# Three-stage decoder over sixteen sequences, last stage on 128 routed tokens

A Trainium2 kernel in raw Bass, and a series of changes to it. Each change is traced through the code, then its result is given.

The kernel pipelines stages a, b and c over 16 batches of 256 tokens: `ORDER` lists the steps, the batch number, the stage's skew and the step's plus signs together give the round in which a step handles a batch, and each compute engine goes through its own steps in that order. Every engine has its own instruction stream, so data passes between engines only behind hand-written waits on `Signal` counts, most of them advancing by a fixed number per batch. Stage c normalises the tokens, ranks them by a router score and stores their rows to `token_rows`. It then gathers 128 selected rows by an indirect DMA and runs attention and a gated feed-forward on them. The sync engine loads inputs and stores rows and outputs, TensorE fills eight PSUM banks, and several SBUF buffers and banks are reused under different names within one batch.

## The inputs

The reference program's inputs, by name, type and shape:

~~~text
x: float32 [16, 256, 256]
ctx_1024: float32 [16, 256, 256]
L0_attn_w_attn: float32 [768, 256]
L0_attn_w_proj: float32 [256, 256]
L0_xattn_W_diff: float32 [256, 256]
L0_xattn_b_diff: float32 [256]
L0_xattn_ln_g: float32 [256]
L0_xattn_ln_b: float32 [256]
L0_xattn_W1: float32 [1024, 256]
L0_xattn_b1: float32 [1024]
L0_xattn_W2: float32 [256, 1024]
L0_xattn_b2: float32 [256]
L0_ffn_w_router: float32 [256]
L0_ffn_W_qkv: float32 [768, 256]
L0_ffn_W_out: float32 [256, 256]
L0_ffn_g1: float32 [256]
L0_ffn_g2: float32 [256]
L0_ffn_W1: float32 [682, 256]
L0_ffn_W2: float32 [682, 256]
L0_ffn_W3: float32 [256, 682]
~~~

## The kernel

This version passes the check below. Parts that the changes do not touch are left out, as marked.

~~~python
from contextlib import ExitStack
import numpy as np
import concourse.bass as bass
from concourse import mybir
F32 = mybir.dt.float32
F32R = mybir.dt.float32r
BF16 = mybir.dt.bfloat16
ALU = mybir.AluOpType
ACT = mybir.ActivationFunctionType
AX = mybir.AxisListType
B, T, D = 16, 256, 256
P = 128
TT = T // P
DC = D // P
NH, HD = 16, 16
R = 128
MLP = 1024
FF = 682
FFP = 768
FG = 342
LN_EPS, RMS_EPS, DEN_EPS, PROB_EPS = 1e-5, 1e-6, 1e-6, 1e-8
NEG = -3.0e38
LEAST = float(np.finfo(np.float32).tiny)
NRAW = 3
ROW = D * TT
W = 2 * D + 1
CONST = {}
_at = 0
for _name, _n in (("ident", P), ("iota", 1), ("even", 1), ("odd", 1), ("minus_half", TT), ("den_eps", 1),
                  ("tri_ones", P), ("head_block", P), ("tie_bound", TT * T), ("iota_row", P), ("token", TT)):
    CONST[_name] = slice(_at, _at + _n)
    _at += _n
NCONST = _at
EARLY = CONST["tri_ones"].start
ORDER = """
a_y+ c_w2 c_att+ b_up_1+ b_down_0+ b_up_2+ c_dput+ b_gelu_1+ a_yhi+ b_ghi_1+ a_mean c_o+ b_glo_1+ c_w3 c_w0
b_gelu_2+ a_done+ c_xo+ c_h2put+ c_h2sq+ c_h2lo+ b_mean b_ghi_2+ c_h2hi+ b_gelu_3+ a_proj+ b_glo_2+ a_normed b_ghi_3+
c_w4 c_h2tp+ b_glo_3+ c_gate_0+ b_normed b_kept+ b_o+ b_omean+ c_gate_1+ b_fb2+ a_kept+ b_frstd+ b_up_3+
b_down_1+ c_gu_0+ a_ylo+ c_h2rms+ c_hx+ c_gtlo_0+ a_rstd b_onormed+ b_down_2+ b_down_3+ c_gu_1+ b_tanhk b_rstd
c_tanh_0+ b_qb b_orstd+ c_tanh_1+ c_gu_2+ c_gthi_0+ c_gtp_0+ c_gtp_1+ c_ff_0+ a_tp b_done+ c_gthi_1+ a_thi c_gtlo_1+
c_mean c_rstd c_rms1 a_tlo c_y+ b_tanhq c_ff_1+ b_v b_pnorm b_vput c_normed a_q c_put+ a_k a_qout c_sbc
c_rscore a_kout b_diff a_val c_rank b_log b_dtp a_ktp a_phi_q a_phi_k c_sel c_idx c_idxput c_pick a_vput
b_vq b_rtp b_ratio a_csum b_sid b_dput a_kput a_kq a_mask b_rput c_hsc c_ht c_hput c_qk c_ob
a_sput c_qkput a_state a_den b_sexp c_score_0 c_max_0 c_exp_0 c_max_1 b_fput c_w5 a_dput b_fmean a_scput_0 a_scput_1 b_fd
c_v c_exp_1 c_vput c_w6 c_etput_0 a_scput_2 a_score_0 c_etp_0 c_score_1 a_scput_3 c_w7 c_w1 c_etp_1 c_max_2
c_etput_1 a_score_1 b_htp b_fnormed a_att_0 c_etp_2 c_exp_2 c_w8 a_scput_4 b_hhi c_max_3 b_hlo
a_scput_5 a_scput_6 c_dinv b_up_0 a_scput_7 c_exp_3 c_etput_2 c_etp_3 a_dinv c_dtp c_dbc c_etput_3 b_glo_0
b_gelu_0 b_ghi_0 c_w9 a_att_1
""".split()
SKEW = {"a": 0, "b": 1, "c": 2}
STEPS = [(name.rstrip("+"), SKEW[name[0]] + name.count("+")) for name in ORDER]
FIRST = STEPS[0][0]
WEIGHTS_AT = {(0, "c_w0"): 2, (0, "a_qout"): 1, (0, "c_w1"): 1, (1, "c_w2"): 1, (1, "c_w3"): 1, (1, "c_w4"): 2, (1, "c_w5"): 1, (1, "c_w6"): 1, (1, "c_w7"): 1, (1, "c_w8"): 1, (1, "c_w9"): 1}
WARM_AT = {}
WARM_START = 14
FILL = 1 + max(skew for _, skew in STEPS)
class Signal:
    def __init__(self, sem, per_row):
        self.sem, self.per_row = sem, per_row
    def __call__(self, b, k=None):
        return self.sem, b * self.per_row + (self.per_row if k is None else k)
def first(b):
    return isinstance(b, int) and b == 0
def final(b):
    return isinstance(b, int) and b == B - 1
def rounds(eng, steps, weights=None, warm=None):
    def one(i, outside=True):
        for name, skew in STEPS:
            if weights and outside and (i, name) in WEIGHTS_AT:
                weights(WEIGHTS_AT[i, name])
            if warm and outside and (i, name) in WARM_AT:
                warm(i, WARM_AT[i, name])
            if name in steps and not (outside and not 0 <= i - skew < B):
                steps[name](i - skew)
    for i in range(FILL):
# ... lines 76 to 80 left out
def decoder(nc, x, ctx_in, ctx_t, consts, vec_bc, vec_cols, w_a, w_proj, w_diff, w_1, w_2, w_cqk, w_cv, w_out, w_gu, w_3, token_rows, out):
    ctx = ExitStack()
    with ctx:
        def sb(name, shape, dt=F32):
            return ctx.enter_context(nc.sbuf_tensor(name, shape, dt))
        def sig(name, per_row=1):
            return Signal(ctx.enter_context(nc.semaphore(name)), per_row)
        const = sb("const", [P, NCONST])
        C = {n: const[:, s] for n, s in CONST.items()}
# ... lines 90 to 101 left out
        def pair(name, shape):
            return sb(name + "_hi", shape, F32R), sb(name + "_lo", shape, F32R)
# ... lines 104 to 122 left out
        A_MASKED = ((a_s1, a_s2, a_s3, a_e0), (a_s4, a_s1, a_s2, a_s3))
# ... lines 124 to 143 left out
        qb = sb("q_bias", [P, TT, D])
        rows = sb("norm_x2_rms", [P, TT, 2 * D + 4])
        c_norm, x2 = rows[:, :, 0:D], rows[:, :, D:2 * D]
        b_st = sb("b_st", [P, TT, 6])
        b_mv = sb("b_mv", [P, TT, 2])
        b_rs = sb("b_rs", [P, TT])
        f_st = sb("f_st", [P, TT, 6])
        f_mv = sb("f_mv", [P, TT, 2])
        f_rs = sb("f_rs", [P, TT])
        b_sum = sb("b_sum", [P, 2 * TT])
        b_scale = sb("b_scale", [P, 2 * TT])
        b_shift = sb("b_shift", [P, 2 * TT])
        b_z = sb("b_z", [P, TT])
        raw = sb("w_raw_or_stage_c", [P, NRAW, MLP])
        parts = [raw[:, n // 2, n % 2 * ROW:(n % 2 + 1) * ROW] for n in range(2 * NRAW)]
        y_out = parts[0][:, 0:D]
        c_hx = parts[0][:, D:2 * D]
        ob = parts[1].rearrange("p (t d) -> p t d", t=TT)
        c_e = parts[2:4]
        c_et23 = sb("c_et23", [P, 2, 512])
        c_et = [*parts[4:6], c_et23[:, 0, :], c_et23[:, 1, :]]
        sel = sb("select_by_token", [P, TT, R], BF16)
        index = sb("row_of_slot", [P, 1], mybir.dt.uint32)
        index_out = sb("row_of_slot_out", [P, 1], mybir.dt.uint32)
        batch_at = sb("first_row", [P, 1])
        picked = sb("picked_rows", [P, 2 * D + 4])
        x_sel, x2_sel, r1_sel = picked[:, 0:D], picked[:, D:2 * D], picked[:, 2 * D:W]
        c_hT = sb("c_hT", [P, DC, R])
        c_hs = pair("c_hs", [P, DC, R])
        cq = sb("c_q", [P, DC, R])
        ck = sb("c_k_by_parity", [P, DC, 2, R])
        cv = [sb("c_v_even", [P, D]), sb("c_v_odd", [P, D])]
        c_nmax = sb("c_nmax", [P, NH])
        c_rden = sb("c_rden_or_products", [P, D])
        tie = c_h = c_rden
        c_den = sb("c_den", [P, NH])
        c_rd = sb("c_rd", [P, NH])
        c_h2 = sb("c_h2", [P, D])
        act = raw[:, 2, 0:FFP]
        act_t = pair("gated_t", [P, FFP // P, R])
        c_st = sb("c_st", [P, TT, 6])
        c_mv = sb("c_mv", [P, TT, 2])
        c_rs = sb("c_rs", [P, TT])
        c_ms = sb("c_ms", [P, TT])
        c_r1 = rows[:, :, 2 * D]
        c_sc = sb("c_sc", [P, TT])
        c_rk = sb("c_rank_col", [P, TT])
        c_sq2 = sb("c_sq2", [P, 1])
        c_r2 = sb("c_rms2", [P, 1])
        c_r2h = sb("c_rms2_half", [P, 1])
        c_r2q = sb("c_rms2_square_half", [P, 1])
        bank = [ctx.enter_context(nc.psum_tensor(f"bank{n}", [P, 512], F32)) for n in range(8)]
        a0, a1, a2, b0, b1, c0, c1, c2 = bank
        A_SCORES = (a0, a1, a2, b1)
        loads = [
# ... lines 199 to 208 left out
        LOADS_A, LOADS_B = 3, 4
        FOLD = {LOADS_A + k: k for k in range(DC)}
# ... lines 211 to 233 left out
        b_fd, b_zinv, b_fput = sig("b_fd", TT), sig("b_zinv", TT), sig("b_fput", TT)
        b_fmean, b_frstd, b_fnormed, b_fb2, b_htp, b_hhi, b_hlo = (
            sig("b_fmean", 2 * TT), sig("b_frstd", 2), sig("b_fnormed", TT), sig("b_fb2"), sig("b_htp"),
            sig("b_hhi"), sig("b_hlo"))
        b_up, b_gelu, b_ghi, b_glo, b_down = sig("b_up", 4), sig("b_gelu", 8), sig("b_ghi", 4), sig("b_glo", 4), sig("b_down", 4)
        b_o, b_omean, b_orstd, b_onormed, b_done = (
            sig("b_o"), sig("b_omean", 2 * TT), sig("b_orstd", 2), sig("b_onormed", TT), sig("b_done", TT))
        c_mean, c_rstd, c_normed, c_rms1 = sig("c_mean", 2 * TT), sig("c_rstd", 2), sig("c_normed", TT), sig("c_rms1", 4)
        c_rscore, c_sbc, c_rank, c_sel, c_idx, c_idxput, c_next, c_ob = (
            sig("c_rscore", TT), sig("c_sbc"), sig("c_rank", TT), sig("c_sel", TT), sig("c_idx"), sig("c_idxput"),
            sig("c_next"), sig("c_ob"))
        rows_out, picked_in, y_stored, c_hsc, c_keep, c_hx_s = (
            sig("rows_stored", 16), sig("rows_picked", 16), sig("y_stored", 16), sig("c_hsc"), sig("c_keep"), sig("c_hx"))
        c_ht, c_hput, c_qk, c_v, c_qkput, c_vput = (
            sig("c_ht"), sig("c_hput"), sig("c_qk"), sig("c_v"), sig("c_qkput", 3), sig("c_vput", 2))
        c_score, c_max, c_exp, c_etp, c_etput, c_att = (
            sig("c_score", 2), sig("c_max", 4), sig("c_exp", 16), sig("c_etp", 4), sig("c_etput", 4), sig("c_att"))
        c_dinv, c_dtp, c_dbc, c_dput = sig("c_dinv"), sig("c_dtp"), sig("c_dbc"), sig("c_dput")
        c_o, c_xo, c_h2put, c_h2sq, c_h2rms, c_h2tp, c_h2hi, c_h2lo = (
            sig("c_o"), sig("c_xo"), sig("c_h2put"), sig("c_h2sq"), sig("c_h2rms", 4), sig("c_h2tp"), sig("c_h2hi"), sig("c_h2lo"))
        c_gu, c_tanh, c_gate, c_gtp, c_gthi, c_gtlo, c_ff, c_y = (
            sig("c_gu", 3), sig("c_tanh", 2), sig("c_gate", 4), sig("c_gtp", 2), sig("c_gthi", 2), sig("c_gtlo", 2),
            sig("c_ff"), sig("c_y"))
        passed = sig("passed")
        def rows_of(t):
            return t.rearrange("(b t p) d -> b p t d", b=B, p=P)
        x_rows, ctx_rows, ctx_t_rows, out_rows = rows_of(x), rows_of(ctx_in), rows_of(ctx_t), rows_of(out)
        token_rows_by_p = token_rows.rearrange("(t p) w -> p t w", p=P)
        block = ctx.enter_context(nc.Block())
        def named(*steps):
            return {f.__name__.rstrip("_"): f for f in steps}
        def flat(a):
            return a.rearrange("p a b -> p (a b)")
        def heads(a):
            return a.rearrange("p (h q) -> p h q", h=4)
        def parity(a, m):
            return a.rearrange("p (n m e) -> p n m e", m=2, e=HD)[:, :, m, :]
        GATE = ((c1, c2, 0, 3 * P), (c0, c1, 3 * P, FF - 3 * P))
        G_BANK = (c2, c0)
        @block.sync
        def _(sp):
            sp.dma_start(xin[:, :, :], x_rows[0]).then_inc(x_in.sem, 16)
            sp.dma_start(const[:, 0:EARLY], consts[:, 0:EARLY]).then_inc(const_in.sem, 16)
            for n in range(NRAW):
                if n == DC:
                    sp.dma_start(const[:, EARLY:NCONST], consts[:, EARLY:NCONST]).then_inc(const_rest.sem, 16)
# ... lines 280 to 288 left out
            def next_x(b):
                sp.wait_ge(*a_normed(b))
                sp.sem_inc(passed.sem, 1)
                sp.wait_ge(*a_kept(b))
                sp.sem_inc(passed.sem, 1)
                sp.dma_start(xin[:, :, :], x_rows[b + 1]).then_inc(x_in.sem, 16)
            def next_ctx(b):
                sp.wait_ge(*b_tanhk(b))
                sp.sem_inc(passed.sem, 1)
                sp.dma_start(qc[:, TT:2 * TT, :], ctx_rows[b + 1]).then_inc(ctx_in_s.sem, 16)
            def next_ctx_t(b):
                sp.wait_ge(*b_fd(b))
                sp.sem_inc(passed.sem, 1)
                sp.dma_start(b_f1[:, :, :], ctx_t_rows[b + 1]).then_inc(ctx_t_in.sem, 16)
            def store_rows(b):
                sp.wait_ge(*c_normed(b))
                sp.sem_inc(passed.sem, 1)
                sp.wait_ge(*c_rms1(b))
                sp.sem_inc(passed.sem, 1)
                if not first(b):
                    sp.wait_ge(*picked_in(b - 1))
                    sp.sem_inc(passed.sem, 1)
                sp.dma_start(token_rows_by_p, rows[:, :, 0:W]).then_inc(rows_out.sem, 16)
            def store(b):
                sp.wait_ge(*c_ob(b))
                sp.sem_inc(passed.sem, 1)
                sp.dma_start(out_rows[b], ob[:, :, :]).then_inc(out_done.sem, 16)
            next_x(0)
            next_ctx(0)
            next_ctx_t(0)
            next_x(1)
            with sp.Fori(2, B - 1) as i:
                next_ctx(i - 1)
                store_rows(i - 2)
                store(i - 2)
                next_ctx_t(i - 1)
                next_x(i)
            next_ctx(B - 2)
            store_rows(B - 3)
            store(B - 3)
            next_ctx_t(B - 2)
            for b in (B - 2, B - 1):
                store_rows(b)
                store(b)
            sp.wait_ge(*out_done(B - 1))
            sp.wait_ge(*y_stored(B - 1))
        @block.gpsimd
        def _(pool):
            nc.gpsimd.memset(ones_bf[:, :], 1.0).then_inc(ones_set.sem, 1)
            pool.wait_ge(const_in.sem, 16)
            add_bc = lambda out_, in_, vec: nc.gpsimd.tensor_tensor(
                out_, in_, vec.unsqueeze(1).broadcast_to([P, TT, D]), ALU.add)
            def power(b, source, in_, eps, out_, done):
                pool.wait_ge(*source(b))
                pool.sem_inc(passed.sem, 1)
                nc.gpsimd.tensor_scalar(out_, in_, eps, None, ALU.add).then_inc(done.sem, 1)
                pool.wait_ge(*done(b, 1))
                nc.gpsimd.tensor_tensor(out_, out_, C["minus_half"][:, 0:out_.shape[1]], ALU.pow).then_inc(done.sem, 1)
            def a_rstd_(b):
                power(b, a_mean, a_mv[:, :, 1], LN_EPS, a_rs[:, :], a_rstd)
            def a_kept_(b):
                if not first(b):
                    pool.wait_ge(*b_kept(b - 1))
                    pool.wait_ge(*b_normed(b - 1))
                pool.wait_ge(*x_in(b))
                pool.sem_inc(passed.sem, 1)
                nc.gpsimd.tensor_copy(x1[:, :, :], xin[:, :, :]).then_inc(a_kept.sem, 1)
            def low(out_, full, high, done):
# ... lines 357 to 362 left out
            def b_kept_(b):
                pool.wait_ge(*a_done(b))
                if not first(b):
                    pool.wait_ge(*c_ob(b - 1))
                    pool.wait_ge(*rows_out(b - 1))
                else:
                    pool.wait_ge(vec_in.sem, 48)
                add_bc(x2[:, :, :], x1[:, :, :], ln_b_bc).then_inc(b_kept.sem, 1)
            def b_qb_(b):
                pool.wait_ge(*b_normed(b))
                if not first(b):
                    pool.wait_ge(*b_o(b - 1))
                add_bc(qb[:, :, :], qc[:, 0:TT, :], b_diff_bc).then_inc(b_qb.sem, 1)
# ... lines 376 to 391 left out
            def c_rms1_(b):
                pool.wait_ge(*c_rstd(b))
                nc.gpsimd.tensor_tensor(c_ms[:, :], c_mv[:, :, 1], c_rs[:, :], ALU.mult).then_inc(c_rms1.sem, 1)
                pool.wait_ge(*c_rms1(b, 1))
                nc.gpsimd.tensor_tensor(c_ms[:, :], c_ms[:, :], c_rs[:, :], ALU.mult).then_inc(c_rms1.sem, 1)
                pool.wait_ge(*c_rms1(b, 2))
                pool.sem_inc(passed.sem, 1)
                nc.gpsimd.tensor_scalar(c_ms[:, :], c_ms[:, :], RMS_EPS, None, ALU.add).then_inc(c_rms1.sem, 1)
                pool.wait_ge(*c_rms1(b, 3))
                if not first(b):
                    pool.wait_ge(*rows_out(b - 1))
                nc.gpsimd.tensor_tensor(c_r1, c_ms[:, :], C["minus_half"], ALU.pow).then_inc(c_rms1.sem, 1)
            def c_ob_(b):
                pool.wait_ge(*c_normed(b))
                if not first(b):
                    pool.wait_ge(*out_done(b - 1))
                nc.gpsimd.tensor_tensor(ob[:, :, :], x2, c_norm, ALU.add).then_inc(c_ob.sem, 1)
            def c_pick_(b):
                pool.wait_ge(*c_idxput(b))
                pool.wait_ge(*rows_out(b))
                if not first(b):
                    pool.wait_ge(*c_hx_s(b - 1))
                    pool.wait_ge(*c_h2put(b - 1))
                pool.sem_inc(passed.sem, 1)
                nc.gpsimd.indirect_dma_start(
                    picked[:, 0:W], None, token_rows[:, :], bass.IndirectOffsetOnAxis(ap=index[:, 0:1], axis=0)) \
                    .then_inc(picked_in.sem, 16)
            def c_hx_(b):
                pool.wait_ge(*c_h2put(b))
                pool.wait_ge(*picked_in(b))
                if not first(b):
                    pool.wait_ge(*c_y(b - 1))
                nc.gpsimd.tensor_tensor(c_hx, c_h2[:, :], x2_sel, ALU.add).then_inc(c_hx_s.sem, 1)
            def c_put_(b):
                pool.wait_ge(*c_y(b))
                pool.wait_ge(*c_keep(b))
                pool.wait_ge(*out_done(b))
                pool.sem_inc(passed.sem, 1)
# ... lines 430 to 432 left out
            def c_h2rms_(b):
                pool.wait_ge(*c_h2sq(b))
                pool.sem_inc(passed.sem, 1)
                nc.gpsimd.tensor_scalar(c_r2[:, :], c_sq2[:, :], RMS_EPS, None, ALU.add).then_inc(c_h2rms.sem, 1)
                pool.wait_ge(*c_h2rms(b, 1))
                nc.gpsimd.tensor_tensor(c_r2[:, :], c_r2[:, :], C["minus_half"][:, 0:1], ALU.pow).then_inc(c_h2rms.sem, 1)
                pool.wait_ge(*c_h2rms(b, 2))
                pool.sem_inc(passed.sem, 1)
                nc.gpsimd.tensor_scalar(c_r2h[:, :], c_r2[:, :], 0.5, None, ALU.mult).then_inc(c_h2rms.sem, 1)
                pool.wait_ge(*c_h2rms(b, 3))
                nc.gpsimd.tensor_tensor(c_r2q[:, :], c_r2h[:, :], c_r2[:, :], ALU.mult).then_inc(c_h2rms.sem, 1)
# ... lines 444 to 446 left out
        def _(act_e):
# ... lines 448 to 529 left out
            def b_hhi_(b):
                act_e.wait_ge(*b_htp(b))
                copy(b_s0[0][:, :], b0[:, :], b_hhi)
            def gelu(j):
                def step(b):
                    act_e.wait_ge(*b_up(b, j + 1))
                    if j >= 2:
                        act_e.wait_ge(*b_glo(b, j - 1))
                    for n in range(2):
                        f = 2 * j + n
                        act_in(prob[:, 2 * (j % 2) + n, :], b0[:, n * T:(n + 1) * T], ACT.Gelu,
                               bias=b1p[:, f:f + 1]).then_inc(b_gelu.sem, 1)
                return step
            def gelu_hi(j):
                def step(b):
                    act_e.wait_ge(*b_gelu(b, 2 * j + 2))
                    if j >= 2:
                        act_e.wait_ge(*b_down(b, j - 1))
                    copy((b_s2, b_s1)[j % 2][0][:, :], flat(prob[:, 2 * (j % 2):2 * (j % 2) + 2, :]), b_ghi)
# ... lines 549 to 562 left out
                def step(b):
                    act_e.wait_ge(*c_max(b, g + 1))
                    if g >= 2:
                        act_e.wait_ge(*c_etp(b, g - 1))
                    if g == 0 and not first(b):
                        act_e.wait_ge(*c_dinv(b - 1))
                    for j, (c, m) in enumerate(((0, 0), (0, 1), (1, 0), (1, 1))):
                        n, head = 4 * g + j, c * NH // DC + 2 * g + m
                        act_in(c_e[g % 2][:, j * R:(j + 1) * R], (c1, c2)[g % 2][:, j * R:(j + 1) * R], ACT.Exp,
                               bias=c_nmax[:, n:n + 1], accum_out=c_den[:, head:head + 1]).then_inc(c_exp.sem, 1)
                return step
            def c_etput_(g):
                def step(b):
                    act_e.wait_ge(*c_etp(b, g + 1))
                    copy(c_et[g], c0[:, :], c_etput)
# ... lines 578 to 593 left out
                def step(b):
                    gate_bank, _, _, n = GATE[j]
                    act_e.wait_ge(*c_gu(b, j + 1))
                    if j == 0:
                        act_e.wait_ge(*c_h2rms(b, 3))
                    act_in(c_e[j][:, 0:n], gate_bank[:, 0:n], ACT.Tanh, scale=c_r2h[:, 0:1]).then_inc(c_tanh.sem, 1)
                return step
            def c_gthi_(j):
                def step(b):
                    act_e.wait_ge(*c_gtp(b, j + 1))
                    copy(flat(act_t[0][:, 3 * j:3 * j + 3, :]), G_BANK[j][:, 0:3 * P], c_gthi)
# ... lines 605 to 615 left out
        def _(dve):
# ... lines 617 to 629 left out
            def statistics(b, src, st, mv, mean):
                for t in range(TT):
                    nc.vector.bn_stats(st[:, t, :], src[:, t, :]).then_inc(mean.sem, 1)
                for t in range(TT):
                    dve.wait_ge(*mean(b, t + 1))
                    dve.sem_inc(passed.sem, 1)
                    nc.vector.bn_aggr(mv[:, t, :], st[:, t, :]).then_inc(mean.sem, 1)
            def normalise(b, dst, src, mv, rs, rstd, normed):
                dve.wait_ge(*rstd(b))
# ... lines 639 to 651 left out
            def a_tlo_(b):
                dve.wait_ge(*a_thi(b))
                low(flat(a_tr[1][:, :, :]), a0[:, :], flat(a_tr[0][:, :, :]), a_tlo)
                if first(b):
                    dve.wait_ge(const_rest.sem, 16)
                    nc.vector.tensor_copy(ident_bf[:, :], ident).then_inc(v_zero.sem, 1)
                    tt(mask_bf[:, :], tri, ident, ALU.subtract).then_inc(v_zero.sem, 1)
                    nc.vector.tensor_copy(iota_bf[:, :], C["iota_row"]).then_inc(v_zero.sem, 1)
                    nc.vector.tensor_copy(token_bf[:, :], C["token"]).then_inc(v_zero.sem, 1)
                    nc.vector.memset(batch_at[:, :], 0.0).then_inc(v_zero.sem, 1)
                    dve.wait_ge(v_zero.sem, 10)
                    ts(mask_bf[:, :], mask_bf[:, :], NEG, None, ALU.mult).then_inc(v_zero.sem, 1)
            def phi(out_, e, done):
                stt(out_, e, 1.0, out_, ALU.min, ALU.add).then_inc(done.sem, 1)
            def a_phi_q_(b):
                dve.wait_ge(*a_qout(b))
# ... lines 668 to 683 left out
            def a_dinv_(b):
                dve.wait_ge(*a_dput(b))
                nc.vector.reciprocal(a_e1[:, :], a_e1[:, :]).then_inc(a_dinv.sem, 1)
            def a_scput_(g):
                def step(b):
                    t, n = g // 4, g % 4
                    dve.wait_ge(*a_score(b, t + 1))
                    if g == 3:
                        dve.wait_ge(*a_den(b))
                    if g >= 5:
                        dve.wait_ge(*a_att(b, 1))
                    tt(heads(A_MASKED[t][n][:, :]), heads(A_SCORES[n][:, :]), tri.unsqueeze(1).broadcast_to([P, 4, P]),
                       ALU.mult).then_inc(a_scput.sem, 1)
# ... lines 697 to 701 left out
            def a_done_(b):
                dve.wait_ge(*a_proj(b))
                dve.wait_ge(*a_kept(b))
                tt(flat(x1[:, :, :]), flat(x1[:, :, :]), a1[:, :], ALU.add).then_inc(a_done.sem, 1)
            def b_mean_(b):
                dve.wait_ge(*a_done(b))
                if first(b):
                    dve.wait_ge(vec_in.sem, 48)
                    dve.wait_ge(b1_fold.sem, DC)
                    tt(b1p[:, :], b0[:, 0:MLP // P], b1_col, ALU.add).then_inc(b1_ready.sem, 1)
                if not first(b):
                    dve.wait_ge(*b_normed(b - 1))
# ... lines 714 to 719 left out
            def b_pnorm_(b):
                dve.wait_ge(*b_tanhk(b))
                dve.wait_ge(*b_tanhq(b))
                ts(b_scale[:, :], b_sum[:, :], (0.5 * D + PROB_EPS) / 0.499, None, ALU.add).then_inc(b_scale_s.sem, 1)
                dve.wait_ge(*b_scale_s(b, 1))
                nc.vector.reciprocal(b_scale[:, :], b_scale[:, :]).then_inc(b_scale_s.sem, 1)
                dve.wait_ge(*b_scale_s(b, 2))
                ts(b_shift[:, :], b_scale[:, :], 0.5 / 0.499, None, ALU.mult).then_inc(b_scale_s.sem, 1)
                dve.wait_ge(*b_scale_s(b))
                for s in range(2 * TT):
                    ts(prob[:, s, :], prob[:, s, :], b_scale[:, s:s + 1], b_shift[:, s:s + 1], ALU.mult, ALU.add) \
                        .then_inc(b_pnorm.sem, 1)
            def b_vq_(b):
                dve.wait_ge(*b_vput(b))
                dve.wait_ge(*b_qb(b))
                tt(flat(qb[:, :, :]), b1[:, :], flat(qb[:, :, :]), ALU.add).then_inc(b_vq.sem, 1)
            def b_diff_(b):
                dve.wait_ge(*b_pnorm(b))
# ... lines 738 to 744 left out
            def b_fput_(b):
                dve.wait_ge(*b_vq(b))
                for t, bk in enumerate((b1, b0)):
                    dve.wait_ge(*b_fd(b, t + 1))
                    nc.vector.reciprocal(b_z[:, t:t + 1], bk[:, D:D + 1]).then_inc(b_zinv.sem, 1)
                    dve.wait_ge(*b_zinv(b, t + 1))
                    stt(b_f0[:, t, :], bk[:, 0:D], b_z[:, t:t + 1], qb[:, t, :], ALU.mult, ALU.add) \
# ... lines 752 to 757 left out
            def b_hlo_(b):
                dve.wait_ge(*b_hhi(b))
                low(b_s0[1][:, :], b0[:, :], b_s0[0][:, :], b_hlo)
            def gelu_lo(j):
                def step(b):
                    hi, lo = (b_s2, b_s1)[j % 2]
                    dve.wait_ge(*b_ghi(b, j + 1))
                    low(lo[:, :], flat(prob[:, 2 * (j % 2):2 * (j % 2) + 2, :]), hi[:, :], b_glo)
                return step
            def b_o_(b):
                dve.wait_ge(*b_down(b))
                dve.wait_ge(*b_fb2(b))
                tt(flat(b_f0[:, :, :]), b1[:, :], flat(qb[:, :, :]), ALU.add).then_inc(b_o.sem, 1)
            def b_omean_(b):
                dve.wait_ge(*b_o(b))
# ... lines 773 to 778 left out
            def b_done_(b):
                dve.wait_ge(*b_orstd(b))
                dve.wait_ge(*b_kept(b))
                for t in range(TT):
                    dve.wait_ge(*b_onormed(b, t + 1))
                    stt(x2[:, t, :], b_f0[:, t, :], f_rs[:, t:t + 1], x2[:, t, :], ALU.mult, ALU.add) \
                        .then_inc(b_done.sem, 1)
            def c_mean_(b):
# ... lines 787 to 789 left out
                else:
                    dve.wait_ge(*c_normed(b - 1))
                    dve.wait_ge(*c_rms1(b - 1))
                statistics(b, x2, c_st, c_mv, c_mean)
            def c_normed_(b):
                if not first(b):
                    dve.wait_ge(*c_ob(b - 1))
                    dve.wait_ge(*rows_out(b - 1))
                normalise(b, c_norm, x2, c_mv, c_rs, c_rstd, c_normed)
            def c_rscore_(b):
                for t in range(TT):
                    dve.wait_ge(*c_normed(b, t + 1))
                    nc.vector.tensor_tensor_reduce(out=tie[:, :], in0=c_norm[:, t, :], in1=router_bc, scale=1.0,
                                                   scalar=0.0, op0=ALU.mult, op1=ALU.add,
                                                   accum_out=c_sc[:, t:t + 1]).then_inc(c_rscore.sem, 1)
                    dve.wait_ge(*c_rscore(b, t + 1))
            def c_rank_(b):
                dve.wait_ge(*c_sbc(b))
                for t in range(TT):
                    if t:
                        dve.wait_ge(*c_rank(b, t))
                    stt(tie[:, :], c0[:, 0:T], c_sc[:, t:t + 1], tie_bound[:, t, :], ALU.subtract, ALU.is_gt,
                        accum_out=c_rk[:, t:t + 1]).then_inc(c_rank.sem, 1)
            def c_sel_(b):
                if not first(b):
                    dve.wait_ge(*c_idx(b - 1))
                for t in range(TT):
                    dve.wait_ge(*c_rank(b, t + 1))
                    ts(sel[:, t, :], iota_bf[:, :], c_rk[:, t:t + 1], None, ALU.is_equal).then_inc(c_sel.sem, 1)
            def c_idxput_(b):
                dve.wait_ge(*c_idx(b))
                if not first(b):
                    dve.wait_ge(*picked_in(b - 1))
                nc.vector.tensor_copy(index[:, :], c0[:, T:T + 1]).then_inc(c_idxput.sem, 1)
            def c_hsc_(b):
                dve.wait_ge(*picked_in(b))
                ts(c_h[:, :], x_sel, r1_sel, None, ALU.mult).then_inc(c_hsc.sem, 1)
                if not first(b):
                    dve.wait_ge(*y_stored(b - 1))
                    dve.wait_ge(*c_next(b - 1))
                ts(index_out[:, :], index[:, :], batch_at[:, 0:1], None, ALU.add).then_inc(c_keep.sem, 1)
                dve.wait_ge(*c_keep(b))
                ts(batch_at[:, :], batch_at[:, :], float(T), None, ALU.add).then_inc(c_next.sem, 1)
            def c_max_(g):
                def step(b):
                    dve.wait_ge(*c_score(b, g // 2 + 1))
                    nc.vector.tensor_reduce(c_nmax[:, 4 * g:4 * g + 4], heads((c1, c2)[g % 2][:, :]), axis=AX.X,
                                            op=ALU.max, negate=True).then_inc(c_max.sem, 1)
                return step
            def c_dinv_(b):
                dve.wait_ge(*c_exp(b))
                nc.vector.reciprocal(c_rd[:, :], c_den[:, :]).then_inc(c_dinv.sem, 1)
            def c_o_(b):
                dve.wait_ge(*c_att(b))
                dve.wait_ge(*c_dput(b))
                tt(flat(c_hT[:, :, :]), c1[:, 0:D], c_rden[:, :], ALU.mult).then_inc(c_o.sem, 1)
            def c_h2put_(b):
                dve.wait_ge(*c_xo(b))
                tt(c_h2[:, :], c2[:, 0:D], x_sel, ALU.add).then_inc(c_h2put.sem, 1)
            def c_h2lo_(b):
                dve.wait_ge(*c_h2hi(b))
                low(flat(c_hs[1][:, :, :]), c0[:, 0:D], flat(c_hs[0][:, :, :]), c_h2lo)
            def c_gate_(j):
                def step(b):
                    gate_bank, up_bank, at, n = GATE[j]
                    half = c_e[j][:, 0:n]
                    dve.wait_ge(*c_tanh(b, j + 1))
                    stt(half, half, 1.0, gate_bank[:, 0:n], ALU.add, ALU.mult).then_inc(c_gate.sem, 1)
                    dve.wait_ge(*c_gate(b, 2 * j + 1))
                    if j:
                        dve.wait_ge(*c_gu(b))
                    else:
                        dve.wait_ge(*c_h2rms(b))
                    stt(act[:, at:at + n], half, c_r2q[:, 0:1], up_bank[:, 0:n], ALU.mult, ALU.mult) \
                        .then_inc(c_gate.sem, 1)
                return step
            def c_gtlo_(j):
                def step(b):
                    dve.wait_ge(*c_gthi(b, j + 1))
                    low(flat(act_t[1][:, 3 * j:3 * j + 3, :]), G_BANK[j][:, 0:3 * P],
                        flat(act_t[0][:, 3 * j:3 * j + 3, :]), c_gtlo)
                return step
            def c_y_(b):
                dve.wait_ge(*c_ff(b))
                dve.wait_ge(*c_hx_s(b))
                if not first(b):
                    dve.wait_ge(*y_stored(b - 1))
                tt(y_out, c1[:, 0:D], c_hx, ALU.add).then_inc(c_y.sem, 1)
            for buf in (*vM, *cv):
                nc.vector.memset(buf[:], 0.0).then_inc(v_zero.sem, 1)
            nc.vector.memset(vp[:, :, D:D + 1], -1.0).then_inc(v_zero.sem, 1)
            dve.wait_ge(v_zero.sem, 5)
            dve.wait_ge(const_in.sem, 16)
# ... lines 883 to 892 left out
        def _(pe):
            mm = nc.tensor.matmul
            PASSES = ((0, 0), (0, 1), (1, 0))
            HIGH_LEFT, LOW_LEFT = ((0, 0), (0, 1)), ((1, 0),)
            HIGH_RIGHT, LOW_RIGHT = ((0, 0), (1, 0)), ((0, 1),)
# ... lines 898 to 970 left out
            GROUP = ((0, 0), (0, 1), (1, 0), (1, 1))
            def a_score_(t):
                def step(b):
                    if t == 0:
                        pe.wait_ge(*a_mask(b))
                        pe.wait_ge(*a_dput(b))
                        pe.wait_ge(*a_kput(b))
                        pe.wait_ge(*a_sput(b))
                        if not first(b):
                            pe.wait_ge(*b_fput(b - 1))
                    else:
                        pe.wait_ge(*a_scput(b, 4))
                    for c in range(DC):
                        for n in range(4):
                            r = 32 * n
                            last = mm(A_SCORES[n][:, 2 * c * P:2 * (c + 1) * P], kT[r:r + 32, c, t * P:(t + 1) * P],
                                       qM[r:r + 32, c, t, :, :].rearrange("p m q -> p (m q)"), start=True, stop=True)
                    last.then_inc(a_score.sem, 1)
                return step
            def a_att_(t):
                def step(b):
                    if t == 0:
                        pe.wait_ge(*a_vput(b))
                        pe.wait_ge(*a_scput(b, 5))
                    else:
                        for c in range(DC):
                            mm(a0[:, c * T + P:(c + 1) * T], state[:, c * P:(c + 1) * P], qT[:, c, P:2 * P],
                               start=c == 0, stop=False, skip_group_check=True)
                        pe.wait_ge(*a_scput(b))
                    for j, (c, m) in enumerate(GROUP):
                        for n in range(4):
                            r = 32 * n
                            last = mm(a0[r:r + 32, c * T + t * P:c * T + (t + 1) * P],
                                       vM[m][:, t, c * P + r:c * P + r + 32],
                                       A_MASKED[t][n][:, j * P:(j + 1) * P], start=t == 0 and m == 0,
                                       stop=m == 1, skip_group_check=True)
                    last.then_inc(a_att.sem, 1)
# ... lines 1008 to 1065 left out
            def b_htp_(b):
                pe.wait_ge(*b_fnormed(b))
                transposes(b0, prob, DC, TT).then_inc(b_htp.sem, 1)
            def mlp_up(j):
                def step(b):
                    if j == 0:
                        weights(b, LOADS_A + LOADS_B)
                        pe.wait_ge(*b_hhi(b))
                        pe.wait_ge(*b_hlo(b))
                    else:
                        pe.wait_ge(*b_gelu(b, 2 * j))
                    args = ([b0[:, n * T:(n + 1) * T] for n in range(2)],
                            lambda n, p, k: w1[p][:, k, (2 * j + n) * P:(2 * j + n + 1) * P],
                            lambda n, p, k: b_s0[p][:, k * T:(k + 1) * T], DC)
                    some_passes(HIGH_RIGHT + LOW_RIGHT, *args, begin=True, end=True).then_inc(b_up.sem, 1)
                return step
            def mlp_down(j):
                def step(b):
                    part = (b_s2, b_s1)[j % 2]
                    if j == 0:
                        pe.wait_ge(*b_fput(b))
                        if not final(b):
                            pe.wait_ge(*a_scput(b + 1))
                    args = ([b1[:, t * D:(t + 1) * D] for t in range(TT)],
                            lambda t, p, n: part[p][:, n * T + t * P:n * T + (t + 1) * P],
                            lambda t, p, n: w2[p][:, 2 * j + n, :], 2)
                    pe.wait_ge(*b_ghi(b, j + 1))
                    some_passes(HIGH_LEFT, *args, begin=j == 0)
                    pe.wait_ge(*b_glo(b, j + 1))
                    last = some_passes(LOW_LEFT, *args, end=j == 3)
                    last.then_inc(b_down.sem, 1)
# ... lines 1097 to 1109 left out
            def c_ht_(b):
                pe.wait_ge(*c_hsc(b))
                pe.wait_ge(*c_idxput(b))
                for c in range(DC):
                    last = nc.tensor.transpose(c0[:, c * R:(c + 1) * R], c_h[:, c * P:(c + 1) * P], ident)
# ... lines 1115 to 1132 left out
                def step(b):
                    if p == 0:
                        pe.wait_ge(*c_qkput(b))
                        if not first(b):
                            pe.wait_ge(*c_y(b - 1))
                    else:
                        pe.wait_ge(*c_exp(b, 8))
                    for bk in (c1, c2):
                        mm(heads(bk[:, :]), ident_bf[:, :], mask_bf[:, :].unsqueeze(1).broadcast_to([P, 4, P]),
                           start=True, stop=False, skip_group_check=True)
                    for c in range(DC):
                        for n, bk in ((2 * p, c1), (2 * p + 1, c2)):
                            r = 32 * n
                            last = mm(bk[:, 2 * c * R:2 * (c + 1) * R], cq[r:r + 32, c, :],
                                      ck[r:r + 32, c, :, :].rearrange("p m k -> p (m k)"), start=False, stop=True,
                                      skip_group_check=True)
                    last.then_inc(c_score.sem, 1)
                return step
            def c_etp_(g):
                def step(b):
                    pe.wait_ge(*c_exp(b, 4 * g + 4))
                    if g == 0:
                        pe.wait_ge(*c_vput(b))
                    else:
                        pe.wait_ge(*c_etput(b, g))
                    for j in range(4):
                        last = nc.tensor.transpose(c0[:, j * R:(j + 1) * R], c_e[g % 2][:, j * R:(j + 1) * R], ident)
                    last.then_inc(c_etp.sem, 1)
# ... lines 1161 to 1187 left out
            GATE_ARGS = [(bk[:, 0:GATE[0][3]], lambda p, k: c_hs[p][:, k, :],
# ... lines 1189 to 1207 left out
            def c_gu_1_(b):
                gate_product(c0, 0, 1).then_inc(c_gu.sem, 1)
            def c_gu_2_(b):
                pe.wait_ge(*c_gate(b, 1))
                gate_product(c1, 1, 1).then_inc(c_gu.sem, 1)
            def c_gtp_(j):
                def step(b):
                    pe.wait_ge(*c_gate(b, 2 * j + 2))
                    for f in range(3):
                        at = (3 * j + f) * P
                        last = nc.tensor.transpose(G_BANK[j][:, f * R:(f + 1) * R], act[:, at:at + P], ident)
                    last.then_inc(c_gtp.sem, 1)
                return step
            def c_ff_(j):
                def step(b):
                    pe.wait_ge(*c_gthi(b, j + 1))
                    if j == 0:
                        pe.wait_ge(*c_gate(b))
                    for a, (p, q) in enumerate(HIGH_LEFT + LOW_LEFT):
                        if a == 2:
                            pe.wait_ge(*c_gtlo(b, j + 1))
                        for k in range(3 * j, 3 * j + 3):
                            last = mm(c1[:, 0:D], act_t[p][:, k, :], w3[q][:, k, :], start=j == 0 and a == 0 and k == 0,
                                      stop=j == 1 and a == 2 and k == 5, skip_group_check=True)
                    if j:
                        last.then_inc(c_ff.sem, 1)
# ... lines 1234 to 1248 left out
def constants():
# ... lines 1250 to 1258 left out
    c[:, CONST["iota"]] = p[:, None]
    c[:, CONST["iota_row"]] = p[None]
    even = (p // HD % 2 == 0).astype(np.float32)[:, None]
    c[:, CONST["even"]], c[:, CONST["odd"]] = even, 1 - even
    c[:, CONST["minus_half"]] = -0.5
    c[:, CONST["den_eps"]] = DEN_EPS
    return c
def kernel(**inputs):
# ... lines 1267 to 1269 left out
    def by_input(w, n_in):
        return np.ascontiguousarray(w.T.reshape(n_in, P, w.shape[0]).transpose(1, 0, 2))
    def column(v):
        return v.reshape(-1, P).T
# ... lines 1274 to 1278 left out
    arrays = {
        "x": a["x"].reshape(B * T, D),
        "ctx": a["ctx_1024"].reshape(B * T, D),
        "ctx_t": np.ascontiguousarray(a["ctx_1024"].transpose(0, 2, 1)).reshape(B * D, T),
        "consts": constants(),
        "vec_bc": np.ascontiguousarray(np.broadcast_to(np.stack(by_row)[None], (P, 5, D))),
        "vec_cols": np.ascontiguousarray(np.concatenate([column(v) for v in by_col], 1)),
        "w_a": by_input(a["L0_attn_w_attn"], DC),
        "w_proj": by_input(a["L0_attn_w_proj"], DC).reshape(P, -1),
        "w_diff": by_input(a["L0_xattn_W_diff"], DC),
        "w_1": by_input(a["L0_xattn_W1"], DC),
        "w_2": by_input(a["L0_xattn_W2"], MLP // P),
        "w_cqk": by_input(a["L0_ffn_W_qkv"][:2 * D], DC),
        "w_cv": by_input(a["L0_ffn_W_qkv"][2 * D:], DC),
        "w_out": by_input(a["L0_ffn_W_out"], DC),
        "w_gu": by_input(gu, DC),
        "w_3": by_input(w3, FFP // P),
    }
    nc = bacc.Bacc("TRN2", target_bir_lowering=False, num_devices=1)
    args = [nc.dram_tensor(f"in_{k}", v.shape, F32, kind="ExternalInput").ap() for k, v in arrays.items()]
    out = nc.dram_tensor("out_0", (B * T, D), F32, kind="ExternalOutput").ap()
    token_rows = nc.dram_tensor("token_rows", (T, W), F32, kind="Internal").ap()
    decoder(nc, *args, token_rows, out)
    r = run_bass_kernel_spmd(nc, [{f"in_{k}": v for k, v in arrays.items()}], core_ids=[0])
    return r.results[0]["out_0"].reshape(B, T, D)
~~~

## The check

Each version is built for the chip and then run in the instruction-level simulator with its race detector on. The run must end, and the outputs must be finite and agree with the reference within bounds. A version can fail by a data race (a PSUM bank conflict among them), a semaphore race, a deadlock, NaN or inf, wrong values, a read of memory that it has not written, or a refusal by the build. The simulator fills memory that was never written with NaN and refuses most reads of bytes that still belong to an earlier tile.

## Change 1, to the kernel above

~~~diff
--- before.py
+++ after.py
@@ -168,6 +168,7 @@
         batch_at = sb("first_row", [P, 1])
         picked = sb("picked_rows", [P, 2 * D + 4])
         x_sel, x2_sel, r1_sel = picked[:, 0:D], picked[:, D:2 * D], picked[:, 2 * D:W]
+        c_h = sb("c_h_by_slot", [P, D])
         c_hT = sb("c_hT", [P, DC, R])
         c_hs = pair("c_hs", [P, DC, R])
         cq = sb("c_q", [P, DC, R])
@@ -175,7 +176,7 @@
         cv = [sb("c_v_even", [P, D]), sb("c_v_odd", [P, D])]
         c_nmax = sb("c_nmax", [P, NH])
         c_rden = sb("c_rden_or_products", [P, D])
-        tie = c_h = c_rden
+        tie = c_rden
         c_den = sb("c_den", [P, NH])
         c_rd = sb("c_rd", [P, NH])
         c_h2 = sb("c_h2", [P, D])
@@ -258,7 +259,7 @@
         def rows_of(t):
             return t.rearrange("(b t p) d -> b p t d", b=B, p=P)
         x_rows, ctx_rows, ctx_t_rows, out_rows = rows_of(x), rows_of(ctx_in), rows_of(ctx_t), rows_of(out)
-        token_rows_by_p = token_rows.rearrange("(t p) w -> p t w", p=P)
+        token_rows_of = rows_of(token_rows)
         block = ctx.enter_context(nc.Block())
         def named(*steps):
             return {f.__name__.rstrip("_"): f for f in steps}
@@ -305,10 +306,7 @@
                 sp.sem_inc(passed.sem, 1)
                 sp.wait_ge(*c_rms1(b))
                 sp.sem_inc(passed.sem, 1)
-                if not first(b):
-                    sp.wait_ge(*picked_in(b - 1))
-                    sp.sem_inc(passed.sem, 1)
-                sp.dma_start(token_rows_by_p, rows[:, :, 0:W]).then_inc(rows_out.sem, 16)
+                sp.dma_start(token_rows_of[b], rows[:, :, 0:W]).then_inc(rows_out.sem, 16)
             def store(b):
                 sp.wait_ge(*c_ob(b))
                 sp.sem_inc(passed.sem, 1)
@@ -819,17 +817,17 @@
             def c_idxput_(b):
                 dve.wait_ge(*c_idx(b))
                 if not first(b):
-                    dve.wait_ge(*picked_in(b - 1))
-                nc.vector.tensor_copy(index[:, :], c0[:, T:T + 1]).then_inc(c_idxput.sem, 1)
+                    dve.wait_ge(*c_keep(b - 1))
+                    dve.wait_ge(*c_next(b - 1))
+                ts(index[:, :], c0[:, T:T + 1], batch_at[:, 0:1], None, ALU.add).then_inc(c_idxput.sem, 1)
+                dve.wait_ge(*c_idxput(b))
+                ts(batch_at[:, :], batch_at[:, :], float(T), None, ALU.add).then_inc(c_next.sem, 1)
             def c_hsc_(b):
                 dve.wait_ge(*picked_in(b))
                 ts(c_h[:, :], x_sel, r1_sel, None, ALU.mult).then_inc(c_hsc.sem, 1)
                 if not first(b):
                     dve.wait_ge(*y_stored(b - 1))
-                    dve.wait_ge(*c_next(b - 1))
-                ts(index_out[:, :], index[:, :], batch_at[:, 0:1], None, ALU.add).then_inc(c_keep.sem, 1)
-                dve.wait_ge(*c_keep(b))
-                ts(batch_at[:, :], batch_at[:, :], float(T), None, ALU.add).then_inc(c_next.sem, 1)
+                nc.vector.tensor_copy(index_out[:, :], index[:, :]).then_inc(c_keep.sem, 1)
             def c_max_(g):
                 def step(b):
                     dve.wait_ge(*c_score(b, g // 2 + 1))
@@ -1297,7 +1295,7 @@
     nc = bacc.Bacc("TRN2", target_bir_lowering=False, num_devices=1)
     args = [nc.dram_tensor(f"in_{k}", v.shape, F32, kind="ExternalInput").ap() for k, v in arrays.items()]
     out = nc.dram_tensor("out_0", (B * T, D), F32, kind="ExternalOutput").ap()
-    token_rows = nc.dram_tensor("token_rows", (T, W), F32, kind="Internal").ap()
+    token_rows = nc.dram_tensor("token_rows", (B * T, W), F32, kind="Internal").ap()
     decoder(nc, *args, token_rows, out)
     r = run_bass_kernel_spmd(nc, [{f"in_{k}": v for k, v in arrays.items()}], core_ids=[0])
     return r.results[0]["out_0"].reshape(B, T, D)
~~~

The change gives `c_h` its own buffer, enlarges `token_rows` to one region per batch, drops the `picked_in` wait from `store_rows`, and adds `batch_at` in `c_idxput_` instead of `c_hsc_`. Two things are to be checked: whether `index` is rewritten only after the previous batch's gather and copy have read it, and whether every `store_rows` write to `token_rows` is ordered against the gathers in `c_pick_`.

`c_idxput_` waits on `c_keep(b - 1)`, a count of b, before its `ts` writes `index`. That count is raised by `nc.vector.tensor_copy(index_out[:, :], index[:, :])` in `c_hsc_(b - 1)`, which VectorE issues only after `dve.wait_ge(*picked_in(b - 1))`, the gather's full 16 increments. The same `ts` reads `batch_at`; the step of 256 waits on `c_idxput(b)`, and the next batch's read waits on `c_next(b)`. So the gather and the copy are both done with the old `index`, and batch b gets rows offset by 256·b.

`store_rows(b)` writes `token_rows_of[b]`, rows 256·b to 256·b + 255, and `c_pick_(b)` waits on `rows_out(b)`, 16(b + 1), before it gathers there. The store of b + 1 waits on `c_normed(b + 1)`. VectorE reaches that step one round after `c_hsc_(b)`, where it has already waited on `picked_in(b)`. `c_normed_(b + 1)` also waits on `rows_out(b)`, so two stores never mix in that count. Every store is ordered against the gathers, and the regions of different batches are disjoint besides.

Verdict: it passes the check.

Result: the version passed the check.

## Change 2, on top of change 1

~~~diff
--- before.py
+++ after.py
@@ -168,7 +168,6 @@
         batch_at = sb("first_row", [P, 1])
         picked = sb("picked_rows", [P, 2 * D + 4])
         x_sel, x2_sel, r1_sel = picked[:, 0:D], picked[:, D:2 * D], picked[:, 2 * D:W]
-        c_h = sb("c_h_by_slot", [P, D])
         c_hT = sb("c_hT", [P, DC, R])
         c_hs = pair("c_hs", [P, DC, R])
         cq = sb("c_q", [P, DC, R])
@@ -176,7 +175,7 @@
         cv = [sb("c_v_even", [P, D]), sb("c_v_odd", [P, D])]
         c_nmax = sb("c_nmax", [P, NH])
         c_rden = sb("c_rden_or_products", [P, D])
-        tie = c_rden
+        tie = c_h = c_rden
         c_den = sb("c_den", [P, NH])
         c_rd = sb("c_rd", [P, NH])
         c_h2 = sb("c_h2", [P, D])
@@ -325,9 +324,10 @@
             store_rows(B - 3)
             store(B - 3)
             next_ctx_t(B - 2)
-            for b in (B - 2, B - 1):
-                store_rows(b)
-                store(b)
+            store_rows(B - 2)
+            store(B - 2)
+            store_rows(B - 1)
+            store(B - 1)
             sp.wait_ge(*out_done(B - 1))
             sp.wait_ge(*y_stored(B - 1))
         @block.gpsimd
~~~

The change removes the separate `c_h` buffer, makes `c_h` share `c_rden` with `tie` again, and writes the last two iterations of a sync-engine loop as four calls. Two things are to be checked: whether each writer of `c_rden` comes after the last reader of its previous contents as `tie`, `c_h` or `c_rden`, and whether the four calls keep the loop's order and batch numbers.

VectorE writes `tie` in `c_rscore_` and `c_rank_`, and `c_sel_` waits for `c_rank(b, t + 1)` at t = 0 and 1 before `c_hsc_` writes `c_h`. `c_ht_` waits on `c_hsc(b)`. `c_score_0` and `c_score_1` follow `c_ht` on TensorE, whose matmuls complete in program order (the Trainium skill, "TensorE: Matmul & The Clock Gate"). `c_max_` on VectorE waits on `c_score`, and `c_exp_` on ScalarE waits on `c_max`. Both engines pass these in round b + 2; `c_dput+`, awaited by `c_o_` before it reads `c_rden`, has its turn in round b + 3. `c_o_(b)` precedes `c_rscore_(b + 1)` in VectorE's FIFO, and the latter first waits on `c_normed`, raised by VectorE instructions after `c_o_`. Each writer follows the last reader.

The Python loop took b = 14, then 15, calling `store_rows(b)` and `store(b)` each time. The four calls name B - 2 and B - 1 in that order. `sp.Fori(2, B - 1)` covers batches 0 to 12 and B - 3 is 13, so all 16 are stored once, in order.

Verdict: it passes the check.

Result: the version passed the check.

## Change 3, on top of change 1

~~~diff
--- before.py
+++ after.py
@@ -43,7 +43,7 @@
 b_vq b_rtp b_ratio a_csum b_sid b_dput a_kput a_kq a_mask b_rput c_hsc c_ht c_hput c_qk c_ob
 a_sput c_qkput a_state a_den b_sexp c_score_0 c_max_0 c_exp_0 c_max_1 b_fput c_w5 a_dput b_fmean a_scput_0 a_scput_1 b_fd
 c_v c_exp_1 c_vput c_w6 c_etput_0 a_scput_2 a_score_0 c_etp_0 c_score_1 a_scput_3 c_w7 c_w1 c_etp_1 c_max_2
-c_etput_1 a_score_1 b_htp b_fnormed a_att_0 c_etp_2 c_exp_2 c_w8 a_scput_4 b_hhi c_max_3 b_hlo
+c_etput_1 a_score_1 b_htp b_fnormed a_att_0 c_etp_2 c_exp_2 c_w8 a_scput_4 b_hhi c_max_3 b_hlo c_rstd c_rms1
 a_scput_5 a_scput_6 c_dinv b_up_0 a_scput_7 c_exp_3 c_etput_2 c_etp_3 a_dinv c_dtp c_dbc c_etput_3 b_glo_0
 b_gelu_0 b_ghi_0 c_w9 a_att_1
 """.split()
@@ -168,7 +168,6 @@
         batch_at = sb("first_row", [P, 1])
         picked = sb("picked_rows", [P, 2 * D + 4])
         x_sel, x2_sel, r1_sel = picked[:, 0:D], picked[:, D:2 * D], picked[:, 2 * D:W]
-        c_h = sb("c_h_by_slot", [P, D])
         c_hT = sb("c_hT", [P, DC, R])
         c_hs = pair("c_hs", [P, DC, R])
         cq = sb("c_q", [P, DC, R])
@@ -176,7 +175,7 @@
         cv = [sb("c_v_even", [P, D]), sb("c_v_odd", [P, D])]
         c_nmax = sb("c_nmax", [P, NH])
         c_rden = sb("c_rden_or_products", [P, D])
-        tie = c_rden
+        tie = c_h = c_rden
         c_den = sb("c_den", [P, NH])
         c_rd = sb("c_rd", [P, NH])
         c_h2 = sb("c_h2", [P, D])
~~~

The change lists `c_rstd` and `c_rms1` at a second place in `ORDER` and puts `c_h` back into the buffer shared by `tie` and `c_rden`. Two things are to be checked: whether semaphores `c_rstd` and `c_rms1` advance per batch by the 2 and 4 that their waits assume, and whether every write of `c_h` into `c_rden` is ordered against the buffer's other uses.

`rounds` calls `steps[name](i - skew)` for every entry of `STEPS` whose step the engine has, so a name listed twice runs twice for one b. `c_rstd` has 2 per row, the two increments of `power`: one on `ALU.add`, one on `ALU.pow`, with `pool.wait_ge(*done(b, 1))` between. At b = 0 the first call leaves the count at 2. In the second call the add rewrites `c_rs`, but the wait asks for 1 and is already met, so nothing orders the pow's read of `c_rs` behind that add: a data race on `c_rs`. `c_rms1_` also runs twice, 8 increments for 4, with its inner waits already met; it stands after `c_rstd` in GpSimd's queue, so `c_rs` is met first. The surplus would harm a chip too: batch 0 leaves `c_rstd` at 4, all that `c_normed_(1)` asks.

`c_sel_` waits out both `c_rank` counts before `c_hsc_` writes `c_h`, `c_ht_` waits on `c_hsc(b)`, and `c_max_` waits on `c_score`, issued after `c_ht`, before VectorE writes `tie` again. That sharing holds; the race on `c_rs` remains.

Verdict: it fails with a data race.

Result: the version failed with a data race.

~~~text
RaceCondition: Single-core race (core 0)
READ(c_rs) without proper synchronization with prior op WRITE(c_rs) which is Pool instruction #49, but this READ is only synchronized with Pool instructions through #40.
Prior Instruction I-279 :  PL TensorScalarPtr out=[dt.float32@c_rs_set:[[2, 128], [1, 2]]] in=[dt.float32@c_mv_set+1:[[4, 128], [2, 2]], 0.00001] op0=AluOpType.add reverse0=False op1=AluOpType.bypass reverse1=False apply_transpose=False is_tensor_scalar_addr=False is_scalar_tensor_tensor=False is_tensor_tensor_scan=False negate_second_output=False  update:S[c_rstd]++1
Current Instruction I-281 :  PL TensorTensor wait:S[c_rstd]>=1 out=[dt.float32@c_rs_set:[[2, 128], [1, 2]]] in=[dt.float32@c_rs_set:[[2, 128], [1, 2]], dt.float32@const_set+131:[[1032, 128], [1, 2]]] op=AluOpType.pow  update:S[c_rstd]++1
~~~
